# A change to a kernel

A Trainium2 kernel in Tile for eight cores. Each change is traced through the code before it is run; then its result is given, and at the end why.

## The inputs

From the reference program:

~~~python
kernel_name = 'mk_conv_preact_d2_conv_nchw384_d61436'
def setup_float32(seed: int = 0):
    np.random.seed(seed)
    _w = jnp.asarray
    def _rec_inputs():
        import jax
        import jax.numpy as jnp
        _gk = jax.random.key(0)
        x = -0.0003483 + 1 * jax.random.normal(jax.random.fold_in(_gk, 1), (1, 384, 192, 192), jnp.float32)
        return x
    x = _rec_inputs()
    def _L0_conv_setup():
        import jax, jax.numpy as jnp
        import numpy as np
        from jax import lax
        DIM = 384
        HEADS = 8
        DS = 2
        def _topk_softmax(attn, kk):
            idx = lax.top_k(attn, kk)[1]
            mask = jax.nn.one_hot(idx, attn.shape[-1], dtype=attn.dtype).sum(-2)
            return jax.nn.softmax(jnp.where(mask > 0, attn, -jnp.inf), axis=-1)
        key = jax.random.key(0)
        ks = jax.random.split(key, 6)
        d = DIM
        x = jax.random.normal(ks[0], (1, d, 192, 192), jnp.float32)
        w_qkv = jax.random.normal(ks[1], (3 * d, d), jnp.float32) * 0.02
        b_qkv = jnp.zeros((3 * d,), jnp.float32)
        w_dw = jax.random.normal(ks[2], (3 * d, 1, 3, 3), jnp.float32) * 0.1
        b_dw = jnp.zeros((3 * d,), jnp.float32)
        w_proj = jax.random.normal(ks[3], (d, d), jnp.float32) * 0.02
        b_proj = jnp.zeros((d,), jnp.float32)
        temperature = jnp.ones((HEADS, 1, 1), jnp.float32)
        a1 = jnp.array([0.2], jnp.float32)
        a2 = jnp.array([0.2], jnp.float32)
        a3 = jnp.array([0.2], jnp.float32)
        a4 = jnp.array([0.2], jnp.float32)
        return {'x': x, 'w_qkv': w_qkv, 'b_qkv': b_qkv, 'w_dw': w_dw, 'b_dw': b_dw, 'w_proj': w_proj, 'b_proj': b_proj, 'temperature': temperature, 'a1': a1, 'a2': a2, 'a3': a3, 'a4': a4}
    _L0_conv_all = _L0_conv_setup()
    _L0_conv_in = {k: v for k, v in _L0_conv_all.items() if k in ('w_qkv', 'b_qkv', 'w_dw', 'b_dw', 'w_proj', 'b_proj', 'temperature', 'a1', 'a2', 'a3', 'a4', )}
    del _L0_conv_all
    def _L1_conv_setup():
        import jax, jax.numpy as jnp
        import numpy as np
        STRIDE = 1
        PAD = 3
        def _dwconv(x, w, stride, pad):
            C = x.shape[1]
            return jax.lax.conv_general_dilated(x, w, window_strides=(stride, stride), padding=[(pad, pad), (pad, pad)], dimension_numbers=('NCHW', 'OIHW', 'NCHW'), feature_group_count=C)
        key = jax.random.key(0)
        k1, k2 = jax.random.split(key)
        x = jax.random.normal(k1, (16, 384, 64, 64), dtype=jnp.float32)
        k_sz = 7
        fan_out = 1 * k_sz * k_sz
        std = np.sqrt(2.0 / fan_out).astype(np.float32)
        weight = jax.random.normal(k2, (384, 1, k_sz, k_sz), dtype=jnp.float32) * std
        return {'x': x, 'weight': weight}
    _L1_conv_all = _L1_conv_setup()
    _L1_conv_in = {k: v for k, v in _L1_conv_all.items() if k in ('weight', )}
    del _L1_conv_all
    return {
        "x": x,
        "L0_conv_w_qkv": _L0_conv_in["w_qkv"],
        "L0_conv_b_qkv": _L0_conv_in["b_qkv"],
        "L0_conv_w_dw": _L0_conv_in["w_dw"],
        "L0_conv_b_dw": _L0_conv_in["b_dw"],
        "L0_conv_w_proj": _L0_conv_in["w_proj"],
        "L0_conv_b_proj": _L0_conv_in["b_proj"],
        "L0_conv_temperature": _L0_conv_in["temperature"],
        "L0_conv_a1": _L0_conv_in["a1"],
        "L0_conv_a2": _L0_conv_in["a2"],
        "L0_conv_a3": _L0_conv_in["a3"],
        "L0_conv_a4": _L0_conv_in["a4"],
        "L1_conv_weight": _L1_conv_in["weight"],
    }
def setup_inputs():
    return {k: jnp.asarray(v).astype(jnp.bfloat16) for k, v in setup_float32(0).items()}
~~~

## The kernel

This version passes the check below. Lines that stand in the diff are not repeated here, as marked.

~~~python
import numpy as np
import ml_dtypes
import concourse.bass as bass
from concourse import mybir
from concourse.libnrt import ArmIdentity, get_dma_mask_from_physical
from concourse.kernels.custom_comms.mesh import tile_mesh_allgather_device, tile_mesh_alltoall_device
BF = mybir.dt.bfloat16
F32 = mybir.dt.float32
ALU = mybir.AluOpType
ACTF = mybir.ActivationFunctionType
AX = mybir.AxisListType
GROUPS = [list(range(8))]
NPX = 12 * 192 * 192
KS = (24, 32, 36, 38)
SEGS = ((0, 1, 2), (2, 3, 4, 5), (5, 6, 7))
BLKS = ((0, 1, 2), (1, 2, 3, 4), (3, 4, 5))
SOFF = (0, 3, 7)
BOFF = (0, 192, 448)
def input_shard_spec():
    return {"L1_conv_weight": (("core_a", "core_b", "hbm"), None, None, None)}
class Pack:
    def __init__(self):
        self.parts, self.n = {}, 0
    def add(self, name, a):
        a = np.asarray(a, np.float64)
        p, shape = a.shape[0], a.shape[1:]
        w = int(np.prod(shape))
        self.parts[name] = (p, shape, self.n, a.reshape(p, w))
        self.n += w
    def array(self, dt):
        out = np.zeros((128, self.n))
        for p, _, o, a in self.parts.values():
            out[:p, o:o + a.shape[1]] = a
        return np.ascontiguousarray(out).astype(dt)
    def view(self, tile, name):
        p, shape, o, a = self.parts[name]
        v = tile[0:p, o:o + a.shape[1]]
        if len(shape) == 2:
            v = v.rearrange("p (a b) -> p a b", a=shape[0])
        return v
def kernel(tc, ins, outs):
    nc = tc.nc
    pid = nc.partition_id()
    x = ins["x"][:, :, :, :].rearrange("o c h w -> (o c) h w")
    xk = x.rearrange("(k p) h w -> p k h w", p=128)
    ch = np.arange(384)
    ind = np.zeros((128, 3, 32)); indT = np.zeros((32, 3, 128))
    ind[ch % 128, ch // 128, ch // 12] = 1
    indT[ch // 12, ch // 128, ch % 128] = 1
    perm = np.zeros((49, 49))
    idx = np.arange(49).reshape(7, 7)
    for k in range(4):
        for o_, i_ in zip(idx.ravel(), np.rot90(idx, k).ravel()):
            perm[i_, o_] += 0.25
    segm = np.zeros((128, 10)); oh48 = np.zeros((128, 3, 48)); same = np.zeros((128, 7, 128)); hsel = np.zeros((8, 3, 128))
    pairs = [(a, t) for t in range(3) for a in range(3) if set(SEGS[a]) & set(SEGS[t])]
    for t in range(3):
        for p in range(128):
            c = 128 * t + p
            segm[p, SOFF[t] + SEGS[t].index(c // 48)] = 1
            oh48[p, t, c % 48] = 1
            hsel[c // 48, t, p] = 1
    for i, (a, t) in enumerate(pairs):
        same[:, i, :] = ((128 * a + np.arange(128))[:, None] // 48) == ((128 * t + np.arange(128))[None, :] // 48)
    hmask = np.ones((104, 2)); hmask[0:4, 0] = 0; hmask[100:104, 1] = 0
    upw = np.zeros((96, 192)); upw[np.arange(192) // 2, np.arange(192)] = 1
    CB = Pack()
    CB.add("eye", np.eye(128)); CB.add("ind", ind); CB.add("perm", perm); CB.add("upw", upw); CB.add("eye64", np.concatenate([np.eye(64), np.eye(64)]))
    CE = Pack()
    CE.add("ind", ind); CE.add("indT", indT); CE.add("hsel", hsel)
    CF = Pack()
    CF.add("segm", segm); CF.add("oh48", oh48)
    CF.add("hmask", hmask); CF.add("eye", np.eye(128)); CF.add("same", same)
    edge = np.ones((8, 2)); edge[0, 0] = 0; edge[7, 1] = 0
    t_cb = nc.inline_tensor(CB.array(ml_dtypes.bfloat16), name="c_bf")
    t_cf = nc.inline_tensor(CF.array(np.float32), name="c_f32")
    t_ce = nc.inline_tensor(CE.array(np.float32), name="c_early")
    t_edge = nc.inline_tensor(edge.astype(np.float32), name="c_edge")
    AW = 207 * 7
    Ad = nc.dram_tensor("Ad", [48, AW], BF)
    Td = nc.dram_tensor("Td", [104, 48, 728], BF)
    NCH = 8
    CC = 48 // NCH
    Od = nc.dram_tensor("Od", [48, 192, 192], BF)
    Ld = nc.dram_tensor("Ld", [8, 48, 192 * 192], BF)
    const = tc.sbuf_pool(name="const", bufs=1)
# ... lines 87 to 98 stand in the diff
    b_d = cp.tile([128, 18], BF, name="b_d")
    dw = cp.tile([128, 9, 9], BF, name="dw")
    b_pj = cp.tile([1, 384], BF, name="b_pj")
    tmp8 = cp.tile([8, 1], BF, name="tmp8")
    a_b = cp.tile([128, 4], BF, name="a_b")
    wq = ins["L0_conv_w_qkv"][:, :].rearrange("(t p) c -> p t c", p=128)
    with nc.allow_non_contiguous_dma(reason="small"):
        nc.scalar.dma_start(out=cb[:], in_=t_cb[:, :])
        nc.scalar.dma_start(out=dw[:], in_=ins["L0_conv_w_dw"][:, :, :, :].rearrange("(t p) a i j -> p t (a i j)", p=128))
        for k in range(3):
            nc.sync.dma_start(out=xs_[:, k, 2:26, :], in_=xk[:, k, bass.ds(pid * 24, 24), :])
        nc.scalar.dma_start(out=w7[:], in_=ins["L1_conv_weight"][:, :, :, :].rearrange("c a i j -> c (a i j)"))
        nc.sync.dma_start(out=wqkv_n[:, 0:9], in_=wq[:, :])
# ... lines 112 to 118 stand in the diff
        nc.gpsimd.dma_start(out=edg[:], in_=t_edge[:, :][bass.ds(pid, 1), :].broadcast_to([128, 2]))
        nc.sync.dma_start(out=cf[:], in_=t_cf[:, :])
        nc.sync.dma_start(out=b_pj[:], in_=ins["L0_conv_b_proj"][:].rearrange("(o c) -> o c", o=1))
        nc.sync.dma_start(out=tmp8[:], in_=ins["L0_conv_temperature"][:, :, :].rearrange("h a b -> h (a b)"))
        for i in range(4):
            nc.sync.dma_start(out=a_b[:, i:i + 1], in_=ins[f"L0_conv_a{i+1}"][:].rearrange("(o a) -> o a", o=1).broadcast_to([128, 1]))
    ey, indb, perm_t, upw_t, ey64 = (CB.view(cb, n) for n in ("eye", "ind", "perm", "upw", "eye64"))
    ind32, indTt, hsel_t = (CE.view(ce, n) for n in ("ind", "indT", "hsel"))
    segm_t, oh_t, hm, ey32, same_t = (CF.view(cf, n) for n in ("segm", "oh48", "hmask", "eye", "same"))
    ones32 = cp.tile([128, 1], F32, name="ones32")
    onesb = cp.tile([128, 104], BF, name="onesb")
    mhalf = cp.tile([128, 8], F32, name="mhalf")
    nc.vector.memset(ones32[:], 1.0)
    nc.vector.memset(onesb[:], 1.0)
    nc.vector.memset(mhalf[:], -0.5)
    psp_c = tc.psum_pool(name="psp", bufs=2)
    psp = psp_c.__enter__()
    def bankA(dt=F32):
# ... lines 137 to 158 stand in the diff
    pt = bankB(BF)
    nc.tensor.transpose(pt[0:49, 0, 0:48], w7[:], ey[0:48, 0:48])
    w7T = cp.tile([49, 48], BF, name="w7T")
# ... lines 162 to 180 stand in the diff
    for k in range(3):
        for i in range(36):
            nc.tensor.matmul(ps1[:, 0, 0:32], xc[:, k, 128 * i:128 * i + 128], indb[:, k, :], start=(n == 0), stop=(n == 107))
            n += 1
    sq = cp.tile([128, 3, 2], F32, name="sq")
    junk = cp.tile([128, 4608], BF, name="junk", tag="Z")
    for k in range(3):
        nc.scalar.activation(out=junk[:, 0:2688], in_=xc[:, k, 0:2688], func=ACTF.Square, accum_out=sq[:, k, 0:1])
        nc.vector.scalar_tensor_tensor(out=junk[:, 2688:4608], in0=xc[:, k, 2688:4608], scalar=1.0, in1=xc[:, k, 2688:4608],
                                       op0=ALU.mult, op1=ALU.mult, accum_out=sq[:, k, 1:2])
    sm1 = cp.tile([128, 32], F32, name="sm1")
    nc.vector.tensor_copy(out=sm1[:], in_=ps1[:, 0, 0:32])
    pst = bankB()
    nc.tensor.matmul(pst[0:32, 0, 0:1], sm1[:], ones32[:], start=True, stop=True)
    for k in range(3):
        nc.tensor.matmul(pst[0:32, 0, 2:4], ind32[:, k, :], sq[:, k, :], start=(k == 0), stop=(k == 2))
    st1 = cp.tile([32, 2], F32, name="st1")
    nc.vector.tensor_copy(out=st1[:, 0:1], in_=pst[0:32, 0, 0:1])
# ... lines 199 to 204 stand in the diff
        nc.vector.tensor_scalar(out=m2[:], in0=sums, scalar1=1.0 / NPX, scalar2=None, op0=ALU.mult)
        nc.vector.tensor_copy(out=mr[:, 0], in_=m2[:, 0])
        nc.vector.tensor_tensor(out=m2[:, 0], in0=m2[:, 0], in1=m2[:, 0], op=ALU.mult)
        nc.vector.scalar_tensor_tensor(out=m2[:, 1], in0=m2[:, 1], scalar=1e-5, in1=m2[:, 0], op0=ALU.add, op1=ALU.subtract)
        nc.gpsimd.tensor_tensor(out=mr[:, 1], in0=m2[:, 1], in1=mhalf[0:npart, 0:ng], op=ALU.pow)
        return mr
    s1s = cp.tile([32, 2], F32, name="s1s")
    nc.vector.tensor_reduce(out=s1s[:], in_=st1g[:].rearrange("p r f -> p f r"), axis=AX.X, op=ALU.add)
    mr1 = mean_rstd(s1s[:].unsqueeze(2), 32, 1, "mr1")
    pch = bankB()
# ... lines 215 to 221 stand in the diff
    mhl = cp.tile([128, 3, 2], BF, name="mhl")
    nc.vector.tensor_copy(out=mhl[:, :, 0], in_=chn[:, :, 0])
    nc.vector.tensor_tensor(out=mhl[:, :, 1], in0=chn[:, :, 0], in1=mhl[:, :, 0], op=ALU.subtract)
    pbi = bankB()
    for t in range(9):
        for k in range(3):
            nc.tensor.matmul(pbi[:, 0, 2 * t:2 * t + 2], wT[:, k, 128 * t:128 * t + 128], mhl[:, k, :], start=(k == 0), stop=(k == 2))
# ... lines 229 to 266 stand in the diff
    evp = evc.__enter__()
    def pads(tt):
# ... lines 269 to 275 stand in the diff
                for i in range(2):
                    rr = 4 * u + 2 * i
                    nc.tensor.matmul(pq[:, i, 0:384], wT[:, k, 128 * t:128 * t + 128], xs_[:, k, rr:rr + 2, :].rearrange("p h w -> p (h w)"),
                                     start=(k == 0), stop=(k == 2))
            ev = evp.tile([128, 2, 2, 192], BF, name="ev")
            nc.scalar.activation(out=ev[:].rearrange("p a b w -> p a (b w)"), in_=pq[:, :, 0:384], func=ACTF.Identity, bias=bias[:, t:t + 1])
# ... lines 282 to 287 stand in the diff
        ps = [bankB(), bankB()]
        for tap in range(9):
            di, dj = tap // 3, tap % 3
            for q in range(2):
                for i in range(2):
                    for j in range(2):
                        r0 = 6 * j + 3 * q + di
                        nc.tensor.matmul(ps[i][64 * j:64 * j + 64, q, 0:288], dg[64 * i:64 * i + 64, 9 * t + tap, :],
                                         src[64 * i:64 * i + 64, r0:r0 + 3, dj:dj + 96], start=(tap == 0), stop=(tap == 8))
# ... lines 297 to 319 stand in the diff
    for t in range(3):
        k0, kn = 384 + 48 * SEGS[t][0], 48 * len(SEGS[t])
        for n in range(12):
            nc.tensor.matmul(psS[:, 0, so:so + kn], qf[:, n, 128 * t:128 * t + 128], qf[:, n, k0:k0 + kn], start=(n == 0), stop=(n == 11))
        so += kn
    for a in range(2):
        for t in range(3):
            c0 = 384 * a + 128 * t
            for n in range(12):
                nc.tensor.matmul(psG[:, a, 128 * t:128 * t + 128], qf[:, n, c0:c0 + 128], qf[:, n, c0:c0 + 128], start=(n == 0), stop=(n == 11))
    pay = s1.tile([128, 150], F32, name="pay")
    sg = s1.tile([128, 10, 48], F32, name="sg", tag="sgb")
    nc.vector.tensor_tensor(out=sg[:], in0=psS[:, 0, 0:480].rearrange("p (s d) -> p s d", d=48), in1=segm_t.unsqueeze(2).broadcast_to([128, 10, 48]), op=ALU.mult)
    for t in range(3):
        nc.vector.tensor_reduce(out=pay[:, 48 * t:48 * t + 48], in_=sg[:, SOFF[t]:SOFF[t] + len(SEGS[t])].rearrange("p s d -> p d s"), axis=AX.X, op=ALU.add)
    gd = s1.tile([128, 2, 3, 128], F32, name="gd", tag="gda")
    for a in range(2):
        nc.vector.tensor_tensor(out=gd[:, a], in0=psG[:, a, 0:384].rearrange("p (t c) -> p t c", t=3), in1=ey32.unsqueeze(1).broadcast_to([128, 3, 128]), op=ALU.mult)
# ... lines 338 to 417 stand in the diff
    pt = bankB(BF)
    for i in range(10):
        nc.tensor.transpose(pt[:, i // 7, 128 * (i % 7):128 * (i % 7) + 128], bdp[:, i].rearrange("p a c -> p (a c)"), ey)
    nc.vector.tensor_copy(out=AT[:, 0:7].rearrange("p b c -> p (b c)"), in_=pt[:, 0, 0:896])
    nc.scalar.copy(out=AT[:, 7:10].rearrange("p b c -> p (b c)"), in_=pt[:, 1, 0:384])
    g = s1.tile([128, 3, 2, 576], BF, name="g", tag="pool")
    PT = s1.tile([96, 8, 12, 48], BF, name="PT", tag="qT")
    tP = xsT
    psm = psp.tile([128, 2, 512], F32, name="pa", tag="pa")
    for q in range(2):
        for t in range(3):
            ps = bankB()
            nb = len(BLKS[t])
            for bi, B in enumerate(BLKS[t]):
                for j in range(2):
                    nc.tensor.matmul(ps[:, j, 0:288], AT[64 * j:64 * j + 64, BOFF[t] // 64 + bi, :], vd[64 * j:64 * j + 64, B, 288 * q:288 * q + 288],
                                     start=(bi == 0), stop=(bi == nb - 1))
            nc.scalar.activation(out=g[:, t, :, 288 * q:288 * q + 288], in_=ps[:, :, 0:288], func=ACTF.Gelu)
    n = 0
    for q in range(2):
        for j in range(2):
            for i in range(3):
                r = 6 * j + 3 * q + i
                if n % 2 == 0:
                    ps = bankB()
                o_ = ps[0:96, n % 2, 0:384]
                nc.tensor.matmul(o_, onesb[0:1, 0:96], b_pj[:], start=True, stop=False)
                for t in range(3):
                    nc.tensor.matmul(o_, g[:, t, j, 96 * (3 * q + i):96 * (3 * q + i) + 96], wpT[:, t, :], start=False, stop=(t == 2))
                nc.scalar.copy(out=PT[:, :, r, :], in_=o_.rearrange("p (s c) -> p s c", s=8))
                n += 1
            rs = slice(6 * j + 3 * q, 6 * j + 3 * q + 3)
            nc.vector.tensor_tensor(out=tP[:, :, rs], in0=PT[:, :, rs], in1=xsT[:, :, rs], op=ALU.add)
            nc.vector.tensor_tensor(out=tP[:, :, rs], in0=tP[:, :, rs], in1=PT[:, :, rs], op=ALU.mult)
    for r in range(12):
        for f, src in ((0, PT), (1, tP)):
            nc.tensor.matmul(psm[0:104, f, 0:384], onesb[0:96, :], src[:, :, r, :], start=(r == 0), stop=(r == 11))
    p1r = bankB()
    for f in range(2):
        nc.tensor.matmul(p1r[0:104, 0, 32 * f:32 * f + 32], st1[:, f:f + 1].broadcast_to([32, 104]), ey32[0:32, 0:32], start=True, stop=True)
    st1r = cp.tile([104, 2, 32], F32, name="st1r")
    nc.vector.tensor_copy(out=st1r[:].rearrange("p f g -> p (f g)"), in_=p1r[0:104, 0, 0:64])
    st2a = cp.tile([104, 2, 32], F32, name="st2a")
    for f in range(2):
        nc.vector.tensor_reduce(out=st2a[:, f], in_=psm[0:104, f, 0:384].rearrange("p (g c) -> p g c", c=12), axis=AX.X, op=ALU.add)
    st2 = cp.tile([104, 8, 8], F32, name="st2")
    for f in range(2):
        nc.vector.scalar_tensor_tensor(out=st2[:, :, 4 * f:4 * f + 4], in0=st2a[:, f].rearrange("p (s g) -> p s g", g=4), scalar=4.0,
                                       in1=st1r[:, f].rearrange("p (s g) -> p s g", g=4), op0=ALU.mult, op1=ALU.add)
    PTr = cp.tile([96, 100, 48], BF, name="PTr", tag="Z")
    nc.gpsimd.memset(PTr[:, 0:2], 0.0)
    nc.gpsimd.memset(PTr[:, 98:100], 0.0)
    tile_mesh_alltoall_device(tc, PTr[:, 2:98].rearrange("p (r l) c -> p r (l c)", r=8), PT[:].rearrange("p s r c -> p s (r c)"), replica_groups=GROUPS)
    st2g = cp.tile([104, 8, 8], F32, name="st2g")
    tile_mesh_alltoall_device(tc, st2g[:], st2[:], replica_groups=GROUPS)
    s2s = cp.tile([104, 8], F32, name="s2s")
    nc.vector.tensor_reduce(out=s2s[:], in_=st2g[:].rearrange("p r f -> p f r"), axis=AX.X, op=ALU.add)
    mr2 = mean_rstd(s2s[:].rearrange("p (f g) -> p f g", f=2), 104, 4, "mr2")
# ... lines 476 to 481 stand in the diff
    psp_c = tc.psum_pool(name="psp2", bufs=2)
    psp = psp_c.__enter__()
    s2c = tc.sbuf_pool(name="s2", bufs=3)
    s2 = s2c.__enter__()
    odv = Od[:, :, :].rearrange("c (b p) w -> b p c w", b=2)
    ov = outs[0][:, :, :, :].rearrange("o c h w -> (o c) (h w)")
    ovr = outs[0][:, :, :, :].rearrange("o c (b p) w -> b p (o c) w", b=2)
    def arms(engine):
        for arm in tc.SwitchCoreId([engine], n=128):
            r = arm.logical % 8
            tgt = next(a for a in (ArmIdentity(k, n=128) for k in range(128)) if a.logical == arm.logical - r)
            yield arm, r, tgt
    with tc.collective(replica_groups=GROUPS, shared_outs=[Ld[:, :, :]], sems=NCH) as cc:
        for q in range(NCH):
            c0 = CC * q
            PD = s2.tile([96, 100, 2, CC], BF, name="PD")
            (nc.vector.tensor_copy if q == 0 else nc.scalar.copy)(out=PD[:], in_=PTr[:, :, c0:c0 + CC].unsqueeze(2).broadcast_to([96, 100, 2, CC]))
            PDf = PD[:].rearrange("p l d c -> p (l d) c")
            for (a, z) in ((c0, c0 + 4), (c0 + 4, c0 + 6)) if (c0 % 12) == 0 else ((c0, c0 + 2), (c0 + 2, c0 + 6)):
                gq = a // 12
                for b in range(2):
                    pu = bankA()
                    for c in range(a, z):
                        lr0 = 48 * b
                        nc.tensor.matmul(pu[0:104, (c - a) // 2, 192 * ((c - a) % 2):192 * ((c - a) % 2) + 192],
                                         PDf[:, 2 * lr0:2 * lr0 + 104, c - c0], upw_t, start=True, stop=True)
                    nb = (z - a) // 2
                    xv = xr[:, a:z, b, 4:196].rearrange("p (n e) w -> p n e w", e=2)
                    nc.vector.scalar_tensor_tensor(out=xv, in0=xv, scalar=nm[:, b, gq:gq + 1], in1=pu[0:104, 0:nb, 0:384].rearrange("p n (e w) -> p n e w", e=2),
                                                   op0=ALU.subtract, op1=ALU.add)
            o = s2.tile([104, CC, 2, 192], BF, name="o")
            for c in range(c0, c0 + CC):
                gq = c // 12
                T = T1 if c < 24 else T2
                pc = psp.tile([128, 2, 512], F32, name="pb", tag="pb")
                pv = pc[0:104, 0, 0:384].rearrange("p (b w) -> p b w", b=2)
                for dj in range(7):
                    nc.tensor.matmul(pv, T[:, c % 24, :, dj], xr[:, c, :, 1 + dj:193 + dj], start=(dj == 0), stop=(dj == 6))
                tt = s2.tile([104, 2, 192], BF, name="tt")
                nc.scalar.activation(out=tt[:], in_=pv, func=ACTF.Identity, bias=mr2[:, 0, gq:gq + 1], scale=mr2[:, 1, gq:gq + 1])
                nc.vector.tensor_tensor(out=o[:, c - c0], in0=tt[:], in1=xr[:, c, :, 4:196], op=ALU.add)
            for arm, r, tgt in arms(mybir.EngineType.SP):
                for b in range(2):
                    if r:
                        nc.sync.dma_start(out=odv[b][:, c0:c0 + CC, :], in_=o[4:100, :, b, :])
                    else:
                        nc.sync.dma_start(out=ovr[b][:, c0:c0 + CC, :], in_=o[4:100, :, b, :])
            for arm, r, tgt in arms(mybir.EngineType.Pool):
                if r:
                    mask = get_dma_mask_from_physical(int(arm) % 128, int(tgt) % 128)
                    src = Od[c0:c0 + CC, :, :].rearrange("c h w -> c (h w)")
                    cc.remote_dma(Ld[r, c0:c0 + CC, :], src, remote_sem=cc.sems[q], pid=tgt.pa.pnc, routing_id=tgt.pa.rid, dma_engine_mask=mask)
                else:
                    if q == 0:
                        cc.wait_entry_barrier(synchronizes=[Ld[:, :, :]])
                    cc.wait_inc(cc.sems[q], 80, acquire=[Ld[1:8, c0:c0 + CC, :]])
            for arm, r, tgt in arms(mybir.EngineType.SP):
                if r == 0:
                    nc.sync.dma_start(out=ov.rearrange("(r c) f -> r c f", r=8)[1:8, c0:c0 + CC], in_=Ld[1:8, c0:c0 + CC, :])
    for z in (s2c, psp_c, const):
        z.__exit__(None, None, None)
~~~

## The check

Each version is built for the chip and then run in the instruction-level simulator with its race detector on. The run must end, and the outputs must be finite and agree with the reference within bounds. A version can fail by a data race, a semaphore race, a deadlock, NaN or inf, wrong values, a read of memory that it has not written, or a refusal by the build. The simulator fills memory that was never written with NaN and refuses most reads of bytes that still belong to an earlier tile. Tile gives a tile its slot at its first write; tiles of one tag take their slots in the order in which the code first writes them, while other ready work may be reordered; a deadlock over slots is found when the kernel is built. The race detector takes semaphore waits and drains, with what follows from them, as order. Queue order serves between TensorE's matmuls and transposes, except in the row-tile case below; on another engine it does not order a compute instruction's write after an earlier compute instruction's read, whatever the distance. It also counts as data races, when nothing orders them, two engines on one PSUM bank and 32-partition quadrant, reads included; two matmuls from different row tiles of one tiling mode into one bank and quadrant; and two Pool instructions in which different Q7 cores both read or both write the same 16 partitions, the cores being counted from each operand's start partition. A wait on an engine's compute instruction covers its earlier compute instructions. Most reads of SBUF or PSUM bytes last written under another tensor's name are refused, padding included.

## Change 1, to the kernel above

~~~diff
--- before.py
+++ after.py
@@ -87,12 +87,15 @@
     cp = const.__enter__()
     s1c = tc.sbuf_pool(name="s1", bufs=1)
     s1 = s1c.__enter__()
+    ET = mybir.EngineType
+    msc = tc.manual_schedule(engines={ET.PE, ET.DVE, ET.Activation, ET.Pool, ET.SP})
+    msc.__enter__()
     cb = cp.tile([128, CB.n], BF, name="cb")
     cf = cp.tile([128, CF.n], F32, name="cf")
     ce = s1.tile([128, CE.n], F32, name="ce", tag="pool")
     xs_ = cp.tile([128, 3, 28, 192], BF, name="xs_", tag="xs")
-    wqkv_n = s1.tile([128, 12, 384], BF, name="wqkv_n", tag="qT")
-    wp_n = wqkv_n[:, 9:12]
+    wqkv_n = s1.tile([128, 9, 384], BF, name="wqkv_n", tag="qT")
+    wp_n = s1.tile([128, 3, 384], BF, name="wp_n", tag="gda")
     w7 = cp.tile([48, 49], BF, name="w7")
     edg = cp.tile([128, 2], F32, name="edg")
     b_q = cp.tile([128, 9], BF, name="b_q")
@@ -112,7 +115,7 @@
         nc.scalar.dma_start(out=ce[:], in_=t_ce[:, :])
         nc.sync.dma_start(out=xs_[:, :, 0:2, :], in_=xk[:, :, bass.ds((pid * 24 + 190) % 192, 2), :])
         nc.sync.dma_start(out=xs_[:, :, 26:28, :], in_=xk[:, :, bass.ds((pid * 24 + 24) % 192, 2), :])
-        nc.sync.dma_start(out=wp_n, in_=ins["L0_conv_w_proj"][:, :].rearrange("(t p) c -> p t c", p=128))
+        nc.sync.dma_start(out=wp_n[:], in_=ins["L0_conv_w_proj"][:, :].rearrange("(t p) c -> p t c", p=128))
         nc.gpsimd.dma_start(out=b_q[:], in_=ins["L0_conv_b_qkv"][:].rearrange("(t p) -> p t", p=128))
         for j in range(2):
             nc.gpsimd.dma_start(out=b_d[64 * j:64 * j + 64], in_=ins["L0_conv_b_dw"][:].rearrange("(t p) -> p t", p=64))
@@ -137,22 +140,6 @@
         return psp.tile([128, 2, 512] if dt == F32 else [128, 2, 1024], dt, name="pa", tag="pa")
     def bankB(dt=F32):
         return psp.tile([128, 2, 512] if dt == F32 else [128, 2, 1024], dt, name="pb", tag="pb")
-    wT = cp.tile([128, 3, 1152], BF, name="wT")
-    for k in range(3):
-        pt = bankB(BF)
-        for t in range(9):
-            nc.tensor.transpose(pt[:, t // 8, 128 * (t % 8):128 * (t % 8) + 128], wqkv_n[:, t, 128 * k:128 * k + 128], ey)
-        nc.scalar.copy(out=wT[:, k, 0:1024], in_=pt[:, 0, :])
-        nc.scalar.copy(out=wT[:, k, 1024:1152], in_=pt[:, 1, 0:128])
-    wpT = cp.tile([128, 3, 384], BF, name="wpT")
-    pt = bankB(BF)
-    for k in range(3):
-        for t in range(3):
-            c0 = 384 * k + 128 * t
-            nc.tensor.transpose(pt[:, c0 // 1024, c0 % 1024:c0 % 1024 + 128], wp_n[:, t, 128 * k:128 * k + 128], ey)
-    wpf = wpT[:].rearrange("p k o -> p (k o)")
-    nc.vector.tensor_copy(out=wpf[:, 0:1024], in_=pt[:, 0, :])
-    nc.vector.tensor_copy(out=wpf[:, 1024:1152], in_=pt[:, 1, 0:128])
     dg = cp.tile([128, 81, 64], BF, name="dg")
     nc.gpsimd.tensor_tensor(out=dg[:], in0=ey64.unsqueeze(1).broadcast_to([128, 81, 64]),
                             in1=dw[:].rearrange("p t f -> p (t f)").unsqueeze(2).broadcast_to([128, 81, 64]), op=ALU.mult)
@@ -162,19 +149,12 @@
     nc.vector.tensor_copy(out=w7T[:], in_=pt[0:49, 0, 0:48])
     p7 = bankB()
     nc.tensor.matmul(p7[0:48, 0, 0:49], w7T[:], perm_t, start=True, stop=True)
-    Asb = cp.tile([48, 207, 7], BF, name="Asb", tag="Z")
+    Asb = s1.tile([48, 207, 7], BF, name="Asb", tag="xsT")
     nc.vector.memset(Asb[:], 0.0)
     for d in range(7):
         nc.vector.tensor_copy(out=Asb[:, 103 + 3 - d, :], in_=p7[0:48, 0, 7 * d:7 * d + 7])
     nc.sync.dma_start(out=Ad[:, :], in_=Asb[:].rearrange("c u d -> c (u d)"))
     Adh = Ad[:, :].tensor
-    ptp = bankB()
-    tm8 = cp.tile([8, 1], F32, name="tm8")
-    nc.vector.tensor_copy(out=tm8[:], in_=tmp8[:])
-    for t in range(3):
-        nc.tensor.matmul(ptp[:, 0, t:t + 1], hsel_t[:, t, :], tm8[:], start=True, stop=True)
-    tmp_c = cp.tile([128, 3], F32, name="tmp_c")
-    nc.vector.tensor_copy(out=tmp_c[:], in_=ptp[:, 0, 0:3])
     xc = xs_[:, :, 2:26, :].rearrange("p k h w -> p k (h w)")
     ps1 = bankA()
     n = 0
@@ -199,6 +179,16 @@
     nc.vector.tensor_reduce(out=st1[:, 1:2], in_=pst[0:32, 0, 2:4], axis=AX.X, op=ALU.add)
     st1g = cp.tile([32, 8, 2], F32, name="st1g")
     tile_mesh_allgather_device(tc, st1g[:], st1[:], "R p f -> S p R f", replica_groups=GROUPS)
+    wT = cp.tile([128, 3, 1152], BF, name="wT")
+    for k in range(3):
+        pt = bankB(BF)
+        for t in range(9):
+            nc.tensor.transpose(pt[:, t // 8, 128 * (t % 8):128 * (t % 8) + 128], wqkv_n[:, t, 128 * k:128 * k + 128], ey)
+        nc.scalar.copy(out=wT[:, k, 0:1024], in_=pt[:, 0, :])
+        nc.scalar.copy(out=wT[:, k, 1024:1152], in_=pt[:, 1, 0:128])
+    xs2v = s1.tile([128, 3, 12, 192], BF, name="xs2v", tag="qT")
+    xs2 = cp.tile([128, 3, 12, 96], BF, name="xs2", tag="Z")
+    nc.vector.tensor_tensor(out=xs2v[:], in0=xs_[:, :, 2:26:2, :], in1=xs_[:, :, 3:26:2, :], op=ALU.add)
     def mean_rstd(sums, npart, ng, name):
         mr = cp.tile([npart, 2, ng], F32, name=name)
         m2 = cp.tile([npart, 2, ng], F32, name=name + "t")
@@ -215,7 +205,7 @@
     for k in range(3):
         nc.tensor.matmul(pch[:, 0, 2 * k:2 * k + 2], indTt[:, k, :], mr1[:].rearrange("p f o -> p (f o)"), start=True, stop=True)
     chn = cp.tile([128, 3, 2], F32, name="chn")
-    nc.vector.tensor_copy(out=chn[:].rearrange("p k f -> p (k f)"), in_=pch[:, 0, 0:6])
+    ag1_done = nc.vector.tensor_copy(out=chn[:].rearrange("p k f -> p (k f)"), in_=pch[:, 0, 0:6])
     for (a, z) in ((0, 128), (128, 1152)):
         for k in range(3):
             nc.vector.tensor_scalar(out=wT[:, k, a:z], in0=wT[:, k, a:z], scalar1=chn[:, k, 1:2], scalar2=None, op0=ALU.mult)
@@ -229,38 +219,38 @@
     bias = cp.tile([128, 9], F32, name="bias")
     nc.vector.tensor_reduce(out=bias[:], in_=pbi[:, 0, 0:18].rearrange("p (t f) -> p t f", f=2), axis=AX.X, op=ALU.add)
     nc.vector.tensor_tensor(out=bias[:], in0=b_q[:], in1=bias[:], op=ALU.subtract)
+    ptp = bankB()
+    tm8 = cp.tile([8, 1], F32, name="tm8")
+    nc.vector.tensor_copy(out=tm8[:], in_=tmp8[:])
+    for t in range(3):
+        nc.tensor.matmul(ptp[:, 0, t:t + 1], hsel_t[:, t, :], tm8[:], start=True, stop=True)
+    tmp_c = cp.tile([128, 3], F32, name="tmp_c")
+    nc.vector.tensor_copy(out=tmp_c[:], in_=ptp[:, 0, 0:3])
     bd32 = cp.tile([128, 18], F32, name="bd32")
     nc.vector.tensor_copy(out=bd32[:], in_=b_d[:])
-    xs2v = s1.tile([128, 3, 12, 192], BF, name="xs2v", tag="qT")
-    xs2 = cp.tile([128, 3, 12, 96], BF, name="xs2", tag="Z")
-    nc.vector.tensor_tensor(out=xs2v[:], in0=xs_[:, :, 2:26:2, :], in1=xs_[:, :, 3:26:2, :], op=ALU.add)
-    nc.vector.tensor_tensor(out=xs2[:], in0=xs2v[:, :, :, 0::2], in1=xs2v[:, :, :, 1::2], op=ALU.add)
-    xsT = s1.tile([96, 8, 12, 48], BF, name="xsT")
-    for r0 in range(0, 12, 4):
-        pt = bankA(BF)
-        for r in range(4):
-            for k in range(3):
-                c0 = 512 * (r % 2) + 128 * k
-                nc.tensor.transpose(pt[0:96, r // 2, c0:c0 + 128], xs2[:, k, r0 + r, :], ey)
-        for r in range(4):
-            nc.scalar.mul(out=xsT[:, :, r0 + r, :], in_=pt[0:96, r // 2, 512 * (r % 2):512 * (r % 2) + 384].rearrange("p (s c) -> p s c", s=8), mul=0.5)
+    xh = x.rearrange("c h w -> h c w")
+    first_bg = [True]
+    def gate(d):
+        if first_bg[0]:
+            tc.add_manual_dep(d.ins, ag1_done.ins.name, mybir.DependencyInfo(mybir.DependencyClass.Sync, mybir.DependencyReason.DATA), reason="background loads after the first exchange")
+            first_bg[0] = False
     xr = cp.tile([104, 48, 2, 200], BF, name="xr")
-    nc.vector.memset(xr[:, :, :, 0:4], 0.0)
-    nc.vector.memset(xr[:, :, :, 196:200], 0.0)
-    nc.vector.memset(xr[0:4, :, 0, 4:196], 0.0)
-    nc.vector.memset(xr[96:104, :, 1, 4:196], 0.0)
-    xh = x.rearrange("c h w -> h c w")
+    nc.gpsimd.memset(xr[:, :, :, 0:4], 0.0)
+    nc.gpsimd.memset(xr[:, :, :, 196:200], 0.0)
+    nc.gpsimd.memset(xr[0:4, :, 0, 4:196], 0.0)
+    nc.gpsimd.memset(xr[96:104, :, 1, 4:196], 0.0)
+    T1 = cp.tile([104, 24, 104, 7], BF, name="T1")
+    for q in range(16):
+        src = bass.AP(Adh, 3 * q * AW + 103 * 7, [[AW, 3], [-7, 104], [1, 728]])
+        d = nc.sync.dma_start(out=Td[:, 3 * q:3 * q + 3, :].rearrange("p c f -> c p f"), in_=src)
+        gate(d)
+    def load_T(T, half):
+        for q in range(4):
+            nc.sync.dma_start(out=T[:, 6 * q:6 * q + 6].rearrange("p c m d -> p c (m d)"), in_=Td[:, 24 * half + 6 * q:24 * half + 6 * q + 6, :])
     for q in range(8):
         cs = slice(6 * q, 6 * q + 6)
         nc.sync.dma_start(out=xr[4:104, cs, 0, 4:196], in_=xh[0:100, bass.ds(pid * 48 + 6 * q, 6), :])
         nc.sync.dma_start(out=xr[0:100, cs, 1, 4:196], in_=xh[92:192, bass.ds(pid * 48 + 6 * q, 6), :])
-    T1 = cp.tile([104, 24, 104, 7], BF, name="T1")
-    for q in range(16):
-        src = bass.AP(Adh, 3 * q * AW + 103 * 7, [[AW, 3], [-7, 104], [1, 728]])
-        nc.sync.dma_start(out=Td[:, 3 * q:3 * q + 3, :].rearrange("p c f -> c p f"), in_=src)
-    def load_T(T, half):
-        for q in range(4):
-            nc.sync.dma_start(out=T[:, 6 * q:6 * q + 6].rearrange("p c m d -> p c (m d)"), in_=Td[:, 24 * half + 6 * q:24 * half + 6 * q + 6, :])
     load_T(T1, 0)
     qkp = s1.tile([128, 6, 14, 98], BF, name="qkp", tag="pool")
     evc = tc.sbuf_pool(name="ev", bufs=2)
@@ -269,7 +259,7 @@
         nc.vector.memset(tt[:, :, :, 0:1], 0.0)
         nc.vector.memset(tt[:, :, :, 97:98], 0.0)
     pads(qkp)
-    def qkv_tile(t, dst):
+    def qkv_tile(t, dst, hook=None):
         for u in range(7):
             pq = bankA()
             for k in range(3):
@@ -282,6 +272,8 @@
             vm = evp.tile([128, 2, 192], BF, name="vm")
             nc.vector.tensor_tensor(out=vm[:], in0=ev[:, :, 0, :], in1=ev[:, :, 1, :], op=ALU.max)
             nc.vector.tensor_tensor(out=dst[:, 2 * u:2 * u + 2, 1:97], in0=vm[:, :, 0::2], in1=vm[:, :, 1::2], op=ALU.max)
+            if hook:
+                hook()
         nc.vector.tensor_scalar(out=dst[:, 0, 1:97], in0=dst[:, 0, 1:97], scalar1=edg[:, 0:1], scalar2=None, op0=ALU.mult)
         nc.vector.tensor_scalar(out=dst[:, 13, 1:97], in0=dst[:, 13, 1:97], scalar1=edg[:, 1:2], scalar2=None, op0=ALU.mult)
     def dw_tile(t, src, out, o0):
@@ -297,23 +289,43 @@
         for i in range(2):
             nc.scalar.activation(out=out[:, o0 + i].rearrange("p (q f) -> p q f", q=2), in_=ps[i][:, :, 0:288], func=ACTF.Identity,
                                  bias=bd32[:, 2 * t + i:2 * t + i + 1])
-    for t in range(6):
+    qkv_tile(0, qkp[:, 0])
+    wpT = cp.tile([128, 3, 384], BF, name="wpT")
+    pt = bankB(BF)
+    for k in range(3):
+        for t in range(3):
+            c0 = 384 * k + 128 * t
+            nc.tensor.transpose(pt[:, c0 // 1024, c0 % 1024:c0 % 1024 + 128], wp_n[:, t, 128 * k:128 * k + 128], ey)
+    wpf = wpT[:].rearrange("p k o -> p (k o)")
+    nc.vector.tensor_copy(out=wpf[:, 0:1024], in_=pt[:, 0, :])
+    nc.vector.tensor_copy(out=wpf[:, 1024:1152], in_=pt[:, 1, 0:128])
+    nc.vector.tensor_tensor(out=xs2[:], in0=xs2v[:, :, :, 0::2], in1=xs2v[:, :, :, 1::2], op=ALU.add)
+    xsT = s1.tile([96, 8, 12, 48], BF, name="xsT", tag="xsT")
+    for r0 in range(0, 12, 4):
+        pt = bankA(BF)
+        for r in range(4):
+            for k in range(3):
+                c0 = 512 * (r % 2) + 128 * k
+                nc.tensor.transpose(pt[0:96, r // 2, c0:c0 + 128], xs2[:, k, r0 + r, :], ey)
+        for r in range(4):
+            nc.scalar.mul(out=xsT[:, :, r0 + r, :], in_=pt[0:96, r // 2, 512 * (r % 2):512 * (r % 2) + 384].rearrange("p (s c) -> p s c", s=8), mul=0.5)
+    for t in range(1, 6):
         qkv_tile(t, qkp[:, t])
     qk_h = cp.tile([128, 12, 576], BF, name="qk_h", tag="Z")
+    qkT = s1.tile([96, 6, 2, 768], BF, name="qkT", tag="qT")
+    def flip(t):
+        pt = bankA(BF)
+        for i in range(2):
+            for u in range(6):
+                nc.tensor.transpose(pt[0:96, i, 128 * u:128 * u + 128], qk_h[:, 2 * t + i, 96 * u:96 * u + 96], ey)
+            o_ = qkT[:, :, :, 128 * t + 64 * i:128 * t + 64 * i + 64]
+            i_ = pt[0:96, i, 0:768].rearrange("p (u j c) -> p u j c", j=2, c=64)
+            (nc.vector.tensor_copy if i == 0 else nc.scalar.copy)(out=o_, in_=i_)
     for t in range(6):
         dw_tile(t, qkp[:, t], qk_h, 2 * t)
-    qkT = s1.tile([96, 6, 2, 768], BF, name="qkT", tag="qT")
-    for u in range(6):
-        pt = bankA(BF)
-        for B in range(12):
-            nc.tensor.transpose(pt[0:96, B // 6, 128 * (B % 6):128 * (B % 6) + 128], qk_h[:, B, 96 * u:96 * u + 96], ey)
-        for hb in range(2):
-            o_ = qkT[:, u, :, 384 * hb:384 * hb + 384].rearrange("p j (b c) -> p j b c", c=64)
-            i_ = pt[0:96, hb, 0:768].rearrange("p (b j c) -> p j b c", j=2, c=64)
-            if hb == 0:
-                nc.vector.tensor_copy(out=o_, in_=i_)
-            else:
-                nc.scalar.copy(out=o_, in_=i_)
+        if t:
+            flip(t - 1)
+    flip(5)
     qf = qkT[:].rearrange("p u j c -> p (u j) c")
     psS, psG = bankB(), bankB()
     so = 0
@@ -338,80 +350,112 @@
     nc.vector.tensor_reduce(out=pay[:, 144:150], in_=gd[:].rearrange("p a t c -> p (a t) c"), axis=AX.X, op=ALU.add)
     payg = s1.tile([128, 8, 150], F32, name="payg")
     tile_mesh_allgather_device(tc, payg[:], pay[:], "R p f -> S p R f", replica_groups=GROUPS)
+    bdA = s1.tile([128, 640], BF, name="bdA")
+    nc.vector.memset(bdA[:], 0.0)
+    def softmax():
+        def bc(ap, n):
+            return ap.unsqueeze(2).broadcast_to([128, 3, n])
+        smx = s1.tile([128, 1300], F32, name="smx", tag="qT")
+        so_ = [0]
+        def small(a, b=None):
+            w = a * (b or 1)
+            v = smx[:, so_[0]:so_[0] + w]
+            so_[0] += w
+            return v.rearrange("p (a b) -> p a b", a=a) if b else v
+        S = small(150)
+        nc.vector.tensor_reduce(out=S[:], in_=payg[:].rearrange("p r f -> p f r"), axis=AX.X, op=ALU.add)
+        yield
+        nc.vector.tensor_scalar(out=S[:, 144:150], in0=S[:, 144:150], scalar1=1e-24, scalar2=None, op0=ALU.max)
+        yield
+        rn = small(2, 3)
+        nc.gpsimd.tensor_tensor(out=rn[:].rearrange("p a j -> p (a j)"), in0=S[:, 144:150], in1=mhalf[:, 0:6], op=ALU.pow)
+        yield
+        dk = small(3, 48)
+        nc.vector.tensor_tensor(out=dk[:], in0=oh_t, in1=bc(rn[:, 1], 48), op=ALU.mult)
+        yield
+        prk = bankB()
+        for t in range(3):
+            pl = [(i, a) for i, (a, tt) in enumerate(pairs) if tt == t]
+            for n, (i, a) in enumerate(pl):
+                nc.tensor.matmul(prk[:, 0, 48 * t:48 * t + 48], same_t[:, i, :], dk[:, a, :], start=(n == 0), stop=(n == len(pl) - 1))
+        nc.vector.tensor_tensor(out=rn[:, 0], in0=rn[:, 0], in1=tmp_c[:], op=ALU.mult)
+        yield
+        L = small(3, 48)
+        nc.vector.tensor_tensor(out=L[:], in0=S[:, 0:144].rearrange("p (j f) -> p j f", j=3), in1=bc(rn[:, 0], 48), op=ALU.mult)
+        yield
+        nc.vector.tensor_tensor(out=L[:], in0=L[:], in1=prk[:, 0, 0:144].rearrange("p (j f) -> p j f", j=3), op=ALU.mult)
+        yield
+        srt = small(3, 40)
+        wk = small(3, 48)
+        for it in range(5):
+            for j in range(3):
+                src = L[:, j] if it == 0 else wk[:, j]
+                nc.vector.max(out=srt[:, j, 8 * it:8 * it + 8], in_=src)
+                yield
+                if it < 4:
+                    nc.vector.match_replace(out=wk[:, j], in_to_replace=srt[:, j, 8 * it:8 * it + 8], in_values=src, imm_value=-1e30)
+                    yield
+        mx = srt[:, :, 0:1]
+        sE = small(3, 38)
+        nc.vector.tensor_tensor(out=sE[:], in0=srt[:, :, 0:38], in1=mx.broadcast_to([128, 3, 38]), op=ALU.subtract)
+        yield
+        nc.scalar.activation(out=sE[:], in_=sE[:], func=ACTF.Exp)
+        yield
+        E = small(3, 48)
+        nc.vector.tensor_tensor(out=E[:], in0=L[:], in1=mx.broadcast_to([128, 3, 48]), op=ALU.subtract)
+        yield
+        nc.scalar.activation(out=E[:], in_=E[:], func=ACTF.Exp)
+        yield
+        Z = small(4, 3)
+        lo = 0
+        for i, kk in enumerate(KS):
+            nc.vector.tensor_reduce(out=Z[:, i], in_=sE[:, :, lo:kk], axis=AX.X, op=ALU.add)
+            yield
+            if i:
+                nc.vector.tensor_tensor(out=Z[:, i], in0=Z[:, i], in1=Z[:, i - 1], op=ALU.add)
+                yield
+            lo = kk
+        nc.vector.reciprocal(out=Z[:], in_=Z[:])
+        yield
+        nc.vector.tensor_tensor(out=Z[:], in0=Z[:], in1=a_b[:].unsqueeze(2).broadcast_to([128, 4, 3]), op=ALU.mult)
+        yield
+        acc = small(3, 48)
+        mk = small(3, 48)
+        for i, kk in enumerate(KS):
+            d_ = acc if i == 0 else mk
+            nc.vector.tensor_tensor(out=d_[:], in0=L[:], in1=srt[:, :, kk - 1:kk].broadcast_to([128, 3, 48]), op=ALU.is_ge)
+            yield
+            nc.vector.tensor_tensor(out=d_[:], in0=d_[:], in1=bc(Z[:, i], 48), op=ALU.mult)
+            yield
+            if i:
+                nc.vector.tensor_tensor(out=acc[:], in0=acc[:], in1=mk[:], op=ALU.add)
+                yield
+        nc.vector.tensor_tensor(out=acc[:], in0=acc[:], in1=E[:], op=ALU.mult)
+        yield
+        for t in range(3):
+            ns = len(SEGS[t])
+            o0 = BOFF[t] + 48 * SEGS[t][0] - 64 * BLKS[t][0]
+            nc.vector.tensor_tensor(out=bdA[:, o0:o0 + 48 * ns].rearrange("p (s d) -> p s d", d=48), in0=acc[:, t].unsqueeze(1).broadcast_to([128, ns, 48]),
+                                    in1=segm_t[:, SOFF[t]:SOFF[t] + ns].unsqueeze(2).broadcast_to([128, ns, 48]), op=ALU.mult)
+            yield
     vp = s1.tile([128, 3, 14, 98], BF, name="vp", tag="pool")
     pads(vp)
-    for t in range(3):
-        qkv_tile(6 + t, vp[:, t])
+    smg = softmax()
+    def hook(n=4):
+        for _ in range(n):
+            next(smg, None)
+    qkv_tile(6, vp[:, 0])
+    hook(7)
+    for t in (1, 2):
+        qkv_tile(6 + t, vp[:, t], hook)
     T2 = cp.tile([104, 24, 104, 7], BF, name="T2", tag="xs")
     vd = cp.tile([128, 6, 576], BF, name="vd", tag="Z")
     for t in range(3):
         dw_tile(6 + t, vp[:, t], vd, 2 * t)
+        hook(8)
     load_T(T2, 1)
-    bdA = s1.tile([128, 640], BF, name="bdA")
-    nc.vector.memset(bdA[:], 0.0)
-    def bc(ap, n):
-        return ap.unsqueeze(2).broadcast_to([128, 3, n])
-    smx = s1.tile([128, 1300], F32, name="smx", tag="qT")
-    so_ = [0]
-    def small(a, b=None):
-        w = a * (b or 1)
-        v = smx[:, so_[0]:so_[0] + w]
-        so_[0] += w
-        return v.rearrange("p (a b) -> p a b", a=a) if b else v
-    S = small(150)
-    nc.vector.tensor_reduce(out=S[:], in_=payg[:].rearrange("p r f -> p f r"), axis=AX.X, op=ALU.add)
-    nc.vector.tensor_scalar(out=S[:, 144:150], in0=S[:, 144:150], scalar1=1e-24, scalar2=None, op0=ALU.max)
-    rn = small(2, 3)
-    nc.gpsimd.tensor_tensor(out=rn[:].rearrange("p a j -> p (a j)"), in0=S[:, 144:150], in1=mhalf[:, 0:6], op=ALU.pow)
-    dk = small(3, 48)
-    nc.vector.tensor_tensor(out=dk[:], in0=oh_t, in1=bc(rn[:, 1], 48), op=ALU.mult)
-    prk = bankB()
-    for t in range(3):
-        pl = [(i, a) for i, (a, tt) in enumerate(pairs) if tt == t]
-        for n, (i, a) in enumerate(pl):
-            nc.tensor.matmul(prk[:, 0, 48 * t:48 * t + 48], same_t[:, i, :], dk[:, a, :], start=(n == 0), stop=(n == len(pl) - 1))
-    nc.vector.tensor_tensor(out=rn[:, 0], in0=rn[:, 0], in1=tmp_c[:], op=ALU.mult)
-    L = small(3, 48)
-    nc.vector.tensor_tensor(out=L[:], in0=S[:, 0:144].rearrange("p (j f) -> p j f", j=3), in1=bc(rn[:, 0], 48), op=ALU.mult)
-    nc.vector.tensor_tensor(out=L[:], in0=L[:], in1=prk[:, 0, 0:144].rearrange("p (j f) -> p j f", j=3), op=ALU.mult)
-    srt = small(3, 40)
-    wk = small(3, 48)
-    for it in range(5):
-        for j in range(3):
-            src = L[:, j] if it == 0 else wk[:, j]
-            nc.vector.max(out=srt[:, j, 8 * it:8 * it + 8], in_=src)
-            if it < 4:
-                nc.vector.match_replace(out=wk[:, j], in_to_replace=srt[:, j, 8 * it:8 * it + 8], in_values=src, imm_value=-1e30)
-    mx = srt[:, :, 0:1]
-    sE = small(3, 38)
-    nc.vector.tensor_tensor(out=sE[:], in0=srt[:, :, 0:38], in1=mx.broadcast_to([128, 3, 38]), op=ALU.subtract)
-    nc.scalar.activation(out=sE[:], in_=sE[:], func=ACTF.Exp)
-    E = small(3, 48)
-    nc.vector.tensor_tensor(out=E[:], in0=L[:], in1=mx.broadcast_to([128, 3, 48]), op=ALU.subtract)
-    nc.scalar.activation(out=E[:], in_=E[:], func=ACTF.Exp)
-    Z = small(4, 3)
-    lo = 0
-    for i, kk in enumerate(KS):
-        nc.vector.tensor_reduce(out=Z[:, i], in_=sE[:, :, lo:kk], axis=AX.X, op=ALU.add)
-        if i:
-            nc.vector.tensor_tensor(out=Z[:, i], in0=Z[:, i], in1=Z[:, i - 1], op=ALU.add)
-        lo = kk
-    nc.vector.reciprocal(out=Z[:], in_=Z[:])
-    nc.vector.tensor_tensor(out=Z[:], in0=Z[:], in1=a_b[:].unsqueeze(2).broadcast_to([128, 4, 3]), op=ALU.mult)
-    acc = small(3, 48)
-    mk = small(3, 48)
-    for i, kk in enumerate(KS):
-        d_ = acc if i == 0 else mk
-        nc.vector.tensor_tensor(out=d_[:], in0=L[:], in1=srt[:, :, kk - 1:kk].broadcast_to([128, 3, 48]), op=ALU.is_ge)
-        nc.vector.tensor_tensor(out=d_[:], in0=d_[:], in1=bc(Z[:, i], 48), op=ALU.mult)
-        if i:
-            nc.vector.tensor_tensor(out=acc[:], in0=acc[:], in1=mk[:], op=ALU.add)
-    nc.vector.tensor_tensor(out=acc[:], in0=acc[:], in1=E[:], op=ALU.mult)
-    for t in range(3):
-        ns = len(SEGS[t])
-        o0 = BOFF[t] + 48 * SEGS[t][0] - 64 * BLKS[t][0]
-        nc.vector.tensor_tensor(out=bdA[:, o0:o0 + 48 * ns].rearrange("p (s d) -> p s d", d=48), in0=acc[:, t].unsqueeze(1).broadcast_to([128, ns, 48]),
-                                in1=segm_t[:, SOFF[t]:SOFF[t] + ns].unsqueeze(2).broadcast_to([128, ns, 48]), op=ALU.mult)
+    for _ in smg:
+        pass
     AT = s1.tile([128, 10, 128], BF, name="AT", tag="gda")
     bdp = s1.tile([128, 10, 2, 64], BF, name="bdp", tag="sgb")
     nc.vector.tensor_copy(out=bdp[:], in_=bdA[:].rearrange("p (b c) -> p b c", c=64).unsqueeze(2).broadcast_to([128, 10, 2, 64]))
@@ -476,6 +520,7 @@
     nm = cp.tile([104, 2, 4], F32, name="nm")
     for b in range(2):
         nc.vector.tensor_scalar(out=nm[:, b], in0=mr2[:, 0], scalar1=hm[:, b:b + 1], scalar2=None, op0=ALU.mult)
+    msc.__exit__(None, None, None)
     psp_c.__exit__(None, None, None)
     evc.__exit__(None, None, None)
     s1c.__exit__(None, None, None)
~~~

### Trace

1. The hunks in order.
 - `manual_schedule` over PE, DVE, Activation, Pool and SP opens after `s1`. `wqkv_n` shrinks to 9 blocks (tag `qT`). `wp_n` becomes its own tile under `gda`.
 - The `wp_n` DMA target is now `wp_n[:]`.
 - The wT and wpT transposes leave the head.
 - `Asb` moves from `cp`/`Z` to `s1`/`xsT`. `ptp`/`tmp_c` leave.
 - wT transposes and the `xs2v` add come after the first allgather.
 - `ag1_done` names the `chn` copy.
 - `ptp`/`tmp_c` come after `bias`. The four `xr` memsets go from DVE to Pool. The Td DMAs move before the xr loads, the first one gated.
 - `qkv_tile` gains a hook.
 - wpT, xs2 and xsT come after tile 0. `flip` interleaves with `dw_tile`.
 - The softmax becomes a generator driven between V tiles. `bdA` moves earlier.
 - `msc` exits after `nm`.

2. Tag `qT` (one slot): does a tile's first write come before the last read of its predecessor? The order is `wqkv_n` (read by the wT transposes), `xs2v` (written after them in code, read by the `xs2` add), `qkT` (first written in `flip(0)`, after that add), `smx` (first written by the `S` reduce, after the psS/psG matmuls) and `PT`. Each first write follows the last reader of the tile before it. The largest remains `qkT`, 6*2*768*2 = 18432 bytes.

3. Tag `gda`: `wp_n` (2304 B) is last read by the wpT transposes after `qkv_tile(0)`; `gd` (3072 B) is written after psG; then `AT`. Tag `xsT`: `Asb` (2898 B) is read by the DMA to `Ad`, and `xsT` (9216 B) is written later by `nc.scalar.mul`. Tag `Z` is now junk, xs2, qk_h, vd, PTr, in that order of first writes. No slot grows.

4. Tag `pool`: `ce` holds `hsel`, and the `ptp` matmuls moved down. They still precede `pads(qkp)`, the first write of the next tile in that slot. `vp` is first written by `pads(vp)`, after `dw_tile(5)` and `flip(5)`. No cycle appears here under in-order engines.

5. PSUM `pb`, two slots: `prk` is opened inside the generator. `hook(7)` after `qkv_tile(6)` runs: S reduce, max, pow, dk, prk matmuls with the rn multiply, L, L times prk. The seventh step reads `prk` for the last time, before any `dw_tile` asks for two `pb` banks. `psS` and `psG` are read into `sg` and `gd` before that.

6. Generator count: 7 steps, then 15 max and 12 match_replace (34), 4 for sE/E (38), 7 for Z (45), 2 (47), 11 masks (58), 1 (59), 3 stores (62). The calls made are 7 + 7*4*2 = 63, then 24 more that use `next(smg, None)`. `for _ in smg` ends any rest, so `bdp` reads a finished `bdA`. `small` uses 150+6+144+144+120+144+114+144+12+144+144 = 1266 of 1300.

7. `flip(t)`: the source `qk_h[:, 2*t+i, 96u:96u+96]` has partitions (j, c). The transposes fill `pt[0:96, i, 128u:128u+128]`, at most column 768 of 1024 in bank i. The view (u j c) goes to `qkT[..., 128t+64i : +64]`. The old code put block B at 384*(B//6)+64*(B%6) = 64B, and 64*(2t+i) is the same. For t=0, t=3 and t=5 with i=1 the columns start at 64, 448 and 704. DVE reads bank 0 and ACT bank 1, so no bank is shared between them.

8. Gate: `tc.add_manual_dep(d.ins, ag1_done.ins.name, ...)` holds the first Td DMA behind the chn copy. SP then stalls until allgather 1 ends. SP's earlier work, `Asb` to `Ad` and the input loads, needs nothing later on SP, and the xr loads wait on Pool memsets that wait on no SP work issued after the gate. A cycle is not visible. The internals of the exchange are not printed.

9. The Pool memsets. These four lines now run on one engine split over eight Q7 cores:
 `nc.gpsimd.memset(xr[:, :, :, 0:4], 0.0)`
 `nc.gpsimd.memset(xr[:, :, :, 196:200], 0.0)`
 `nc.gpsimd.memset(xr[0:4, :, 0, 4:196], 0.0)`
 `nc.gpsimd.memset(xr[96:104, :, 1, 4:196], 0.0)`
 The first two start at partition 0 and span 104, so partitions 96 to 103 belong to the seventh core, core 6. The third covers partitions 0 to 3 with core 0, as the first two do. The fourth starts at partition 96; counted from its own start, core 0 writes partitions 96 to 103. Is there a wait between? The columns are disjoint: 0:4 and 196:200 against 4:196. No byte is written twice, so no write-after-write dependency arises from the accessed elements, and no other engine touches `xr` in between. The Trainium skill's GPSIMD page says consecutive Pool instructions are not a barrier between Q7 cores, and a wait on the producer's completion is what orders them. No printed line gives such a wait. Core 6 of memsets 1 and 2 and core 0 of memset 4 both write the same 16 partitions, which the check counts as a data race. On DVE the same four lines carried no such question.

10. Could something order it anyway? If the dependency tracker treats strided patterns by their enclosing byte ranges, the interleaved columns would look overlapping and a dependency could appear. Whether that becomes a same-engine wait is not shown. The other printed Pool compute accesses (`dg`, the pow calls, the `PTr` memsets) start at partition 0, so memset 4 is the one printed Pool operand with a shifted start.

11. The remaining places: the xr loads overlap memset 4 on rows 96 to 99 of b=1 and depend on it, so the DMA waits. `T2` under `xs` is loaded after the last `xs_` reader, `qkv_tile(8)`. Exp between Identity calls costs at most a table load.

12. Weighing: the slot order, generator, transposes and gate hold on the printed lines. The shifted Pool memset at partition 96, beside unwaited memsets from partition 0, is the one access with no line closing it. It does not depend on timing for detection. The forecast is a data race among the `xr` memsets, with some doubt left for a tracker that adds the wait.

Verdict before the run: it fails with a data race (chance of passing: 36 in 100).

### Result

The version passed the check.

## Why change 1 passed

A near version deadlocked:

~~~text
concourse.bass_interp.DeadlockException: Deadlock detected!
Tile xs2v_343 (needed by I-345, InstTensorTensor from kernel.py::191) is waiting for a slot of tag 'qT' of pool 's1' (bufs=1); all of that tag's slots are held by wqkv_n_113.
If the tiles on a line above must be live at the same time, raise bufs= for their tag or give some of them another tag.
Core 0, ins I-347, InstTensorReduce from kernel.py::202 deadlocked waiting for instruction I-345, InstTensorTensor from kernel.py::191 to start in instruction I-347
Core 0, ins I-350, InstTensorScalarPtr from kernel.py::195 deadlocked waiting for instruction I-347, InstTensorReduce from kernel.py::202 to complete in instruction I-350
[cut]
~~~

From that version to this one:

~~~diff
--- before.py
+++ after.py
@@ -95,6 +95,6 @@
     ce = s1.tile([128, CE.n], F32, name="ce", tag="pool")
     xs_ = cp.tile([128, 3, 28, 192], BF, name="xs_", tag="xs")
-    wqkv_n = s1.tile([128, 12, 384], BF, name="wqkv_n", tag="qT")
-    wp_n = wqkv_n[:, 9:12]
+    wqkv_n = s1.tile([128, 9, 384], BF, name="wqkv_n", tag="qT")
+    wp_n = s1.tile([128, 3, 384], BF, name="wp_n", tag="gda")
     w7 = cp.tile([48, 49], BF, name="w7")
     edg = cp.tile([128, 2], F32, name="edg")
@@ -116,5 +116,5 @@
         nc.sync.dma_start(out=xs_[:, :, 0:2, :], in_=xk[:, :, bass.ds((pid * 24 + 190) % 192, 2), :])
         nc.sync.dma_start(out=xs_[:, :, 26:28, :], in_=xk[:, :, bass.ds((pid * 24 + 24) % 192, 2), :])
-        nc.sync.dma_start(out=wp_n, in_=ins["L0_conv_w_proj"][:, :].rearrange("(t p) c -> p t c", p=128))
+        nc.sync.dma_start(out=wp_n[:], in_=ins["L0_conv_w_proj"][:, :].rearrange("(t p) c -> p t c", p=128))
         nc.gpsimd.dma_start(out=b_q[:], in_=ins["L0_conv_b_qkv"][:].rearrange("(t p) -> p t", p=128))
         for j in range(2):
@@ -236,4 +236,8 @@
             first_bg[0] = False
     xr = cp.tile([104, 48, 2, 200], BF, name="xr")
+    nc.gpsimd.memset(xr[:, :, :, 0:4], 0.0)
+    nc.gpsimd.memset(xr[:, :, :, 196:200], 0.0)
+    nc.gpsimd.memset(xr[0:4, :, 0, 4:196], 0.0)
+    nc.gpsimd.memset(xr[96:104, :, 1, 4:196], 0.0)
     T1 = cp.tile([104, 24, 104, 7], BF, name="T1")
     for q in range(16):
@@ -306,8 +310,4 @@
         for r in range(4):
             nc.scalar.mul(out=xsT[:, :, r0 + r, :], in_=pt[0:96, r // 2, 512 * (r % 2):512 * (r % 2) + 384].rearrange("p (s c) -> p s c", s=8), mul=0.5)
-    nc.vector.memset(xr[:, :, :, 0:4], 0.0)
-    nc.vector.memset(xr[:, :, :, 196:200], 0.0)
-    nc.vector.memset(xr[0:4, :, 0, 4:196], 0.0)
-    nc.vector.memset(xr[96:104, :, 1, 4:196], 0.0)
     for t in range(1, 6):
         qkv_tile(t, qkp[:, t])
~~~

The place most easily broken is tag `qT` of pool `s1`, which has one slot. The message gives the rule: `xs2v_343` waits while "all of that tag's slots are held by wqkv_n_113".

In the near version `wp_n = wqkv_n[:, 9:12]` was a view of that tile. The `wpT` transposes, which read `wp_n`, now stand after `qkv_tile(0, qkp[:, 0])`, so `wqkv_n` stayed live until then. The `xs2v` add on VectorE could not start. Under `tc.manual_schedule` the engines keep code order, so the reduce into `s1s` (I-347) waited for I-345 to start, and I-350 waited for I-347. The `wT` scaling and `bias` follow on VectorE. `qkv_tile(0, ...)` needs them, and the `wpT` transposes stand behind it on TensorE. The last links come from the code, since the message is cut.

Here `wp_n = s1.tile([128, 3, 384], BF, name="wp_n", tag="gda")` and its load into `wp_n[:]` break the circle. The last readers of `wqkv_n` are the `wT` transposes, printed before the `xs2v` add and needing nothing from it. `gd`, the next tile of `gda`, is first written after the `wpT` transposes.

The diff also moves the `xr` memsets, which take no slot of `qT` and are no part of this fault. They passed the detector too; the run does not print what orders them.

The trace in hindsight. Step 9 went wrong in what it made of "No printed line gives such a wait." The sentence is true, but no ordinary data wait is printed anywhere in this kernel; the builder generates them from tile accesses, so a missing printed wait proves nothing. Its core count is right: core 6 for the memsets from partition 0, core 0 for the one from 96. The hazard is real on trn2 if unordered, and the pass settles nothing about the chip.

Step 9 also inferred no dependency from disjoint columns. Step 10 then named the possibility that interleaved patterns get one, and left it open. Step 12 nevertheless ranked the race first. The likely reason that the memsets passed is a generated order between them; no message names it.

Step 2 had the right tag but closed on code order alone. It never asked what would happen were `wp_n` still inside `wqkv_n`. The numbers recounted (18432, 2304, 3072, 2898, 9216, 62 yields, 63 calls, 1266 columns) stand.

To carry over. When reads move later under a manual schedule, check that every view of a one-slot tile is last read before the next tile of its tag is written, and that no such read depends on that write. In generated-wait code, an unprinted wait between two Pool memsets is an open question, not a finding.
